# A change to a kernel

A Trainium2 kernel in raw Bass. Each change is traced through the code before it is run; then its result is given, and at the end why.

## The inputs

From the reference program:

~~~python
kernel_name = 'mk_conv_preact_d1_conv_nchw256_61aab5'
_drawn_inputs = setup_inputs
def setup_inputs(seed: int = 0):
    np.random.seed(seed)
    _w = jnp.asarray
    def _rec_inputs():
        import jax
        import jax.numpy as jnp
        _gk = jax.random.key(seed)
        x = -0.0002928 + 1 * jax.random.normal(jax.random.fold_in(_gk, 1), (4, 256, 64, 64), jnp.float32)
        return x
    x = _rec_inputs()
    def _L0_conv_setup():
        import jax, jax.numpy as jnp
        import numpy as np
        B, C, H, W = (4, 256, 64, 64)
        CQ = C // 4
        key = jax.random.key(seed)
        k1, k2, k3, k4, k5 = jax.random.split(key, 5)
        x = jax.random.normal(k1, (B, C, H, W), dtype=jnp.float32)
        Wq = jax.random.normal(k2, (CQ, C), dtype=jnp.float32) * (1.0 / np.sqrt(C))
        Wk = jax.random.normal(k3, (CQ, C), dtype=jnp.float32) * (1.0 / np.sqrt(C))
        Wv = jax.random.normal(k4, (C, C), dtype=jnp.float32) * (1.0 / np.sqrt(C))
        gamma = jax.random.normal(k5, (1,), dtype=jnp.float32)
        return {'x': x, 'Wq': Wq, 'Wk': Wk, 'Wv': Wv, 'gamma': gamma}
    _L0_conv_all = _L0_conv_setup()
    _L0_conv_in = {k: v for k, v in _L0_conv_all.items() if k in ('Wq', 'Wk', 'Wv', 'gamma', )}
    del _L0_conv_all
    return {
        "x": x,
        "L0_conv_Wq": _L0_conv_in["Wq"],
        "L0_conv_Wk": _L0_conv_in["Wk"],
        "L0_conv_Wv": _L0_conv_in["Wv"],
        "L0_conv_gamma": _L0_conv_in["gamma"],
    }
def setup_inputs(seed=0):
    import zlib
    import numpy as np
    out = dict(_drawn_inputs(seed))
    spreads = {}
    factors = {}
    for name, (base, spread) in spreads.items():
        noise = np.random.default_rng([zlib.crc32(name.encode()), seed]).standard_normal(out[name].shape)
        drawn = base * np.exp(spread * noise) if base else spread * noise
        out[name] = jnp.asarray(drawn.astype(out[name].dtype))
    for name, factor in factors.items():
        out[name] = (out[name] * factor).astype(out[name].dtype)
    return out
~~~

## The kernel

This version passes the check below. Parts that the changes do not touch are left out, as marked.

~~~python
import concourse.bass as bass
from concourse import mybir
from contextlib import ExitStack
def groupnorm_attention(nc, x, wqT, wkT, wvT, gamma, out):
    f32, f16, i32 = mybir.dt.float32, mybir.dt.float16, mybir.dt.int32
    ALU, ACT, AX = mybir.AluOpType, mybir.ActivationFunctionType, mybir.AxisListType
    BATCH, C, N = x.shape
    P = 128
    H = C // P
    CQ = wqT.shape[1]
    CH = 512
    NCH = N // CH
    T = N // P
    NPC = 4
    PC = N // NPC
    MT = CH // P
    GRP = 4
    RING = 2 * GRP
    VW = C + 2 + C
    VL0 = C + 2
    GN = 8
    NG = 32 // GN
    PROJ = NCH + T
# ... lines 24 to 31 stand in the diff
    xv = x.rearrange("b (h p) n -> b p h n", p=P)
    ov = out.rearrange("b (h p) n -> b p h n", p=P)
    with ExitStack() as ctx:
        def sb(name, shape, dt):
            return ctx.enter_context(nc.sbuf_tensor(name, shape, dt))
# ... lines 37 to 46 stand in the diff
        wqk = sb("wqk", [P, H, P], f32)
        wv = sb("wv", [P, H, C], f32)
        wqkh = sb("wqkh", [P, H, P], f16)
        wqkl = sb("wqkl", [P, H, P], f16)
        wvh = sb("wvh", [P, H, C], f16)
# ... lines 52 to 70 stand in the diff
        cm = sb("cm", [P, 32], f32)
        cv = sb("cv", [P, 32], f32)
        tm = sb("tm", [P, NG, GN], f32)
        tv = sb("tv", [P, NG, GN], f32)
        gmean = sb("gmean", [P, NG], f32)
        gvar = sb("gvar", [P, NG], f32)
        gr = sb("gr", [P, NG], f32)
        gt = sb("gt", [P, NG], f32)
        bm = sb("bm", [P, NG, GN], f32)
        br = sb("br", [P, NG, GN], f32)
        nmean = sb("nmean", [P, 32], f32)
        nrstd = sb("nrstd", [P, 32], f32)
        rscale = sb("rscale", [P, H], f32)
        rbias = sb("rbias", [P, H], f32)
        O = ctx.enter_context(nc.psum_tensor("O", [P, MT, 512], f32))
        S = ctx.enter_context(nc.psum_tensor("S", [P, 2, 512], f32))
        ST = ctx.enter_context(nc.psum_tensor("ST", [P, 2, 512], f32))
        w_in = sem("w_in")
# ... lines 89 to 94 stand in the diff
        w_split = sem("w_split")
        w_hi = sem("w_hi")
        xin_read = sem("xin_read")
        res_coefs = sem("res_coefs")
        coef_step = sem("coef_step")
        coefs_ready = sem("coefs_ready")
        x0_normal = sem("x0_normal")
        xn_ready = sem("xn_ready")
        xh_ready = sem("xh_ready")
        xl_ready = [sem("xl_ready0"), sem("xl_ready1")]
        xl_turn = sem("xl_turn")
# ... lines 106 to 117 stand in the diff
        o_ready = sem("o_ready")
        rden_ready = sem("rden_ready")
        osb_ready = sem("osb_ready")
        ot_ready = sem("ot_ready")
        res_ready = sem("res_ready")
        out_ready = sem("out_ready")
        block = ctx.enter_context(nc.Block())
        ds = bass.ds
        @block.sync
        def _(sp):
            for q in range(4):
                sp.dma_start(x0[:, :, q * N // 4:(q + 1) * N // 4],
                             xv[0, :, :, q * N // 4:(q + 1) * N // 4]).then_inc(x0_in[q], 16)
            sp.dma_start(wqk[:, :, 0:CQ], wqT.rearrange("(h p) q -> p h q", p=P)).then_inc(w_in, 16)
            sp.dma_start(wqk[:, :, CQ:P], wkT.rearrange("(h p) q -> p h q", p=P)).then_inc(w_in, 16)
            sp.dma_start(wv[:, :, :], wvT.rearrange("(h p) v -> p h v", p=P)).then_inc(w_in, 16)
            sp.dma_start(gam[:, :], gamma).then_inc(w_in, 16)
            with sp.Fori(0, BATCH) as b:
# ... lines 136 to 156 stand in the diff
                        sp.dma_start(ov[b, :, :, ds(j * CH, CH)], RES[:, :, :]).then_inc(out_stored, 16)
# ... lines 158 to 197 stand in the diff
                mm(O[:, i, 0:C + 1], ph, V[:, ds(t * VW, C + 1)], start=first, stop=False)
# ... lines 199 to 259 stand in the diff
                    pe.wait_ge(osb_ready, c * MT + i + 1)
                    for h in range(H):
# ... lines 262 to 268 stand in the diff
                    for k in range(MT):
                        i = MT * r + k
                        n = ds(i * CH, CH)
                        for h in range(H):
                            pe.wait_ge(xl_ready[h], b * NPC + 2 * r + k // 2 + 1)
                        pe.wait_ge(proj_bank_free, b * PROJ + i + 1)
                        for h in range(H):
                            mm(O[:, k, :], wqkh[:, h, :], XH[:, h, n], start=h == 0, stop=False)
                            mm(O[:, k, :], wqkl[:, h, :], XH[:, h, n], start=False, stop=False)
                            m = mm(O[:, k, :], wqkh[:, h, :], XL[:, h, n], start=False, stop=h == H - 1)
                        m.then_inc(proj_ready, 1)
                def values(i, k, lag):
                    pe.wait_ge(proj_bank_free, b * PROJ + NCH + i + MT - lag + 1)
                    for h in range(H):
                        xh, xl = XH[:, h, ds(i * P, P)], XL[:, h, ds(i * P, P)]
                        mm(O[:, k, 0:C], xh, wvh[:, h, :], start=h == 0, stop=False)
                        mm(O[:, k, 0:C], xh, wvl[:, h, :], start=False, stop=False)
                        m = mm(O[:, k, 0:C], xl, wvh[:, h, :], start=False, stop=h == H - 1)
                    m.then_inc(proj_ready, 1)
                for half in range(2):
                    with pe.Fori(half * NCH // 2, (half + 1) * NCH // 2) as r:
                        for k in range(MT):
# ... lines 291 to 354 stand in the diff
            for q in range(NPC):
                act.wait_ge(x0_normal, q + 1)
                for h in range(H):
                    nc.scalar.copy(XH[:, h, q * PC:(q + 1) * PC], x0[:, h, q * PC:(q + 1) * PC]).then_inc(xh_ready, 1)
            with act.Fori(0, BATCH) as b:
                def round_values(i, k):
                    act.wait_ge(proj_ready, b * PROJ + NCH + i + 1)
                    nc.scalar.copy(V[:, ds(i * VW, C)], O[:, k, 0:C]).then_inc(proj_hi, 1)
                with act.Fori(0, NCH // MT) as r:
                    for k in range(MT):
                        i = MT * r + k
                        n = ds(i * CH, CH)
                        act.wait_ge(proj_ready, b * PROJ + i + 1)
# ... lines 368 to 384 stand in the diff
                    chunk(b, j, True, True)
                chunk(b, NCH - 1, False, True)
        @block.vector
        def _(dve):
            ve = nc.vector
            def stepper(n, before):
                done = [before]
                def step(ins):
                    done[0] += 1
                    ins.then_inc(coef_step, 1)
                    dve.wait_ge(coef_step, n * COEF + done[0])
                return step, done
            def group_variances(n):
                step, done = stepper(n, 0)
                for h in range(H):
                    last = ve.bn_aggr(mv[:, h, :], stats[:, h, :, :].rearrange("p a b -> p (a b)"))
                step(last)
                ve.tensor_copy(cm[:, 0:H], mv[:, :, 0])
                step(ve.tensor_copy(cv[:, 0:H], mv[:, :, 1]))
                flat = "p a b -> p (a b)"
                ve.transpose(tm[:, :, :].rearrange(flat), cm[:, :])
                step(ve.transpose(tv[:, :, :].rearrange(flat), cv[:, :]))
                step(ve.tensor_reduce(gmean[:, :], tm[:, :, :], axis=AX.X, op=ALU.add))
                step(ve.tensor_scalar(gmean[:, :], gmean[:, :], 1.0 / GN, None, ALU.mult))
                spread = gmean[:, :].unsqueeze(2).to_broadcast([P, NG, GN])
                ve.tensor_copy(bm[:, :, :], spread)
                step(ve.tensor_tensor(tm[:, :, :], tm[:, :, :], spread, ALU.subtract))
                step(ve.tensor_tensor(tm[:, :, :], tm[:, :, :], tm[:, :, :], ALU.mult))
                step(ve.tensor_tensor(tv[:, :, :], tv[:, :, :], tm[:, :, :], ALU.add))
                step(ve.tensor_reduce(gvar[:, :], tv[:, :, :], axis=AX.X, op=ALU.add))
                step(ve.tensor_scalar(gvar[:, :], gvar[:, :], 1.0 / GN, EPS, ALU.mult, ALU.add))
                assert done[0] == COEF_VAR
            def inverse_roots(n):
# ... lines 418 to 420 left out
                                      ALU.logical_shift_right))
                step(ve.tensor_scalar(gr[:, :].bitcast(i32), gt[:, :].bitcast(i32), -1.0, float(RSQRT_GUESS),
                                      ALU.mult, ALU.add))
                for _ in range(3):
                    step(ve.scalar_tensor_tensor(gt[:, :], gr[:, :], -0.5, gr[:, :], ALU.mult, ALU.mult))
                    step(ve.tensor_tensor(gt[:, :], gt[:, :], gvar[:, :], ALU.mult))
                    step(ve.scalar_tensor_tensor(gr[:, :], gt[:, :], 1.5, gr[:, :], ALU.add, ALU.mult))
                ve.transpose(nmean[:, :], bm[:, :, :].rearrange(flat))
                step(ve.tensor_copy(br[:, :, :], gr[:, :].unsqueeze(2).to_broadcast([P, NG, GN])))
                assert done[0] == COEF
# ... lines 431 to 493 stand in the diff
                    dve.wait_ge(rden_ready, c * MT + i + 1)
# ... lines 495 to 511 stand in the diff
            ve.memset(rden[:, 3:4], 0.0).then_inc(out_ready, 2)
            for q in range(NPC):
                dve.wait_ge(x0_in[q], 16)
                for a in range(q * PC // CH, (q + 1) * PC // CH):
                    for h in range(H):
                        last = ve.bn_stats(stats[:, h, a, :], x0[:, h, a * CH:(a + 1) * CH])
            last.then_inc(xin_read, 1)
            dve.wait_ge(xin_read, 2)
            group_variances(0)
            inverse_roots(0)
            dve.wait_ge(coefs_ready, 1)
            for q in range(NPC + 1):
                if q < NPC:
                    for h in range(H):
                        last = normalise(x0[:, h, q * PC:(q + 1) * PC], x0[:, h, q * PC:(q + 1) * PC], h)
                    last.then_inc(x0_normal, 1)
                if q > 0:
                    dve.wait_ge(xh_ready, 2 * q)
                    cols = slice((q - 1) * PC, q * PC)
                    ve.tensor_tensor(XL[:, 0, cols], x0[:, 0, cols], XH[:, 0, cols],
                                     ALU.subtract).then_inc(xl_ready[0], 1)
                if q == 0:
                    dve.wait_ge(w_hi, 1)
                    ve.tensor_tensor(wqkl[:, :, :], wqk[:, :, :], wqkh[:, :, :], ALU.subtract).then_inc(w_split, 1)
                    ve.tensor_tensor(wvl[:, :, :], wv[:, :, :], wvh[:, :, :], ALU.subtract).then_inc(w_split, 1)
            with dve.Fori(0, BATCH) as b:
                def split_values(i, k):
                    dve.wait_ge(proj_hi, b * PROJ + NCH + i + 1)
                    ve.tensor_tensor(V[:, ds(i * VW + VL0, C)], O[:, k, 0:C], V[:, ds(i * VW, C)],
                                     ALU.subtract).then_inc(proj_bank_free, 1)
                with dve.Fori(0, NCH // MT) as r:
                    for k in range(MT):
# ... lines 544 to 565 stand in the diff
                                        ALU.mult, ALU.mult).then_inc(res_coefs, 1)
                with dve.Fori(0, NPC) as j:
                    chunk(b, j, True, False)
                chunk(b, NPC, True, True, coefs=True)
                with dve.Fori(NPC + 1, NCH - 1) as j:
                    chunk(b, j, True, True)
                chunk(b, NCH - 1, False, True)
def kernel(**inputs):
    import numpy as np
# ... lines 575 to 592 left out
~~~

## The check

Each version is built for the chip and then run in the instruction-level simulator with its race detector on. The run must end, and the outputs must be finite and agree with the reference within bounds. A version can fail by a data race, a semaphore race, a deadlock, NaN or inf, wrong values, a read of memory that it has not written, or a refusal by the build. The simulator fills memory that was never written with NaN and refuses most reads of bytes that still belong to an earlier tile.

## Change 1, to the kernel above

~~~diff
--- before.py
+++ after.py
@@ -24,8 +24,8 @@
     VR = 3
     EPS = 1e-5
     SHIFT = 8.0
-    ROWM = 64.0
     RSQRT_GUESS = 0x5F3759DF
+    DSUB = 2
     COEF = 22
     COEF_VAR = 10
     assert 2 * CQ == P and C == H * P and T == 32 and NCH == 8 and T == VR * NCH + 8
@@ -37,10 +37,8 @@
         def sem(name):
             return ctx.enter_context(nc.semaphore(name))
         F1 = sb("F1", [P, N], f16)
-        F2 = sb("F2", [P, N], f16)
         G1 = sb("G1", [P, N], f16)
-        G2 = sb("G2", [P, N], f16)
-        FL = sb("FL", [CQ, N], f16)
+        FGL = sb("FGL", [P, N], f16)
         V = sb("V", [P, T * VW], f16)
         XH = sb("XH", [P, H, N], f16)
         XL = sb("XL", [P, H, N], f16)
@@ -52,19 +50,19 @@
         wvl = sb("wvl", [P, H, C], f16)
         gam = sb("gam", [P, 1], f32)
         ident = sb("ident", [P, P], f32)
-        ident16 = sb("ident16", [P, P], f16)
-        PF = sb("PF", [P, RING, CH], f32)
+        ones = sb("ones", [P, P], f32)
+        SC = sb("SC", [P, T * CH], f32)
         PH = sb("PH", [P, RING, CH], f16)
         PL = sb("PL", [P, RING, CH], f16)
         OSB = sb("OSB", [P, MT, C], f32)
         RES = sb("RES", [P, H, CH], f32)
-        x0 = sb("x0", [P, H, N], f32)
+        x0 = SC[:, 0:H * N].rearrange("p (h n) -> p h n", h=H)
         xin = sb("xin", [P, H, PC], f32)
         xin_res = sb("xin_res", [P, H, CH], f32)
-        XNF = sb("XNF", [P, H, PC], f32)
-        mx = sb("mx", [P, MT, NCH], f32)
+        MX = sb("MX", [P, CH], f32)
         mxc = sb("mxc", [P, MT], f32)
-        mpair = sb("mpair", [P, MT, 2], f16)
+        diag = sb("diag", [P, MT, P], f32)
+        MB = sb("MB", [P, CH], f32)
         rden = sb("rden", [P, MT], f32)
         stats = sb("stats", [P, H, NCH, 6], f32)
         mv = sb("mv", [P, H, 2], f32)
@@ -89,6 +87,7 @@
         x0_in = [sem(f"x0_in{i}") for i in range(4)]
         xin_in = sem("xin_in")
         res_in = sem("res_in")
+        fl_moved = [sem("fl_moved0"), sem("fl_moved1")]
         fg_moved = [sem("fg_moved0"), sem("fg_moved1")]
         out_stored = sem("out_stored")
         consts = sem("consts")
@@ -106,12 +105,18 @@
         proj_ready = sem("proj_ready")
         proj_hi = sem("proj_hi")
         proj_bank_free = sem("proj_bank_free")
-        st_ready = sem("st_ready")
-        st_bank_free = sem("st_bank_free")
-        max_step = sem("max_step")
-        mpair_ready = sem("mpair_ready")
-        mrow_psum = sem("mrow_psum")
-        mrow_ready = sem("mrow_ready")
+        store_turn = sem("store_turn")
+        s_stored = sem("s_stored")
+        s_maxed = sem("s_maxed")
+        maxt_ready = sem("maxt_ready")
+        mxc_ready = sem("mxc_ready")
+        diag_ready = sem("diag_ready")
+        mb_psum = sem("mb_psum")
+        mb_ready = sem("mb_ready")
+        sub_turn = sem("sub_turn")
+        sub_first = sem("sub_first")
+        sub_ready = sem("sub_ready")
+        weighed = sem("weighed")
         s_ready = sem("s_ready")
         exp_done = sem("exp_done")
         pl_ready = sem("pl_ready")
@@ -136,21 +141,20 @@
                 for half in range(2):
                     sp.wait_ge(proj_bank_free, b * PROJ + 4 + 4 * (half + 1))
                     cols = slice(half * N // 2, (half + 1) * N // 2)
-                    sp.dma_start(F1[CQ:P, cols], FL[:, cols]).then_inc(fg_moved[half], 16)
-                    sp.dma_start(F2[CQ:P, cols], F1[0:CQ, cols]).then_inc(fg_moved[half], 16)
+                    sp.dma_start(F1[CQ:P, cols], FGL[0:CQ, cols]).then_inc(fl_moved[half], 16)
                     sp.dma_start(G1[0:CQ, cols], G1[CQ:P, cols]).then_inc(fg_moved[half], 16)
+                    sp.wait_ge(fl_moved[half], 16 * (b + 1))
+                    sp.dma_start(FGL[0:CQ, cols], FGL[CQ:P, cols]).then_inc(fg_moved[half], 16)
                 after = sp.snap((b + 1) % BATCH)
                 for norm in range(2):
                     with sp.Fori(norm * NPC, (norm + 1) * NPC) as j:
                         c = b * NCH + j
+                        split = sp.snap(b * NPC + (j if norm else NPC))
+                        read = sp.snap(b * NPC + (NPC if norm else j) + 2)
                         sp.wait_ge(res_ready, 2 * c + 1)
                         sp.dma_start(xin_res[:, :, :], xv[b, :, :, ds(j * CH, CH)]).then_inc(res_in, 16)
-                        if norm:
-                            sp.wait_ge(xin_read, b * NPC + NPC + 2)
-                            sp.wait_ge(xn_ready, b * NPC + j - NPC + 1)
-                        else:
-                            sp.wait_ge(xn_ready, b * NPC + 1)
-                            sp.wait_ge(xin_read, b * NPC + j + 2)
+                        sp.wait_ge(xin_read, read)
+                        sp.wait_ge(xl_ready[1], split)
                         sp.dma_start(xin[:, :, :],
                                      xv[after, :, :, ds((j - norm * NPC) * PC, PC)]).then_inc(xin_in, 16)
                         sp.wait_ge(out_ready, 2 * c + 4)
@@ -158,40 +162,44 @@
             sp.wait_ge(out_stored, 16 * BATCH * NCH + 1)
         @block.gpsimd
         def _(pool):
-            pool.memset(F2[0:CQ, :], 0.0).then_inc(consts, 1)
-            pool.memset(G2[0:CQ, :], 0.0).then_inc(consts, 1)
             pool.memset(V[:, :].rearrange("p (t w) -> p t w", w=VW)[:, :, C:C + 1], 1.0).then_inc(consts, 1)
+            pool.memset(ones[:, :], 1.0).then_inc(consts, 1)
             pool.memset(ident[:, :], 0.0).then_inc(consts, 1)
-            pool.memset(ident16[:, :], 0.0).then_inc(consts, 1)
-            pool.wait_ge(consts, 5)
-            pool.memset(F2[0:2, :], 1.0).then_inc(consts, 1)
-            pool.wait_ge(consts, 6)
-            pool.memset(F2[0:1, :], ROWM).then_inc(consts, 1)
-            for m in (ident, ident16):
-                pool.affine_select(out=m[:, :], in_=m[:, :], compare_op=ALU.not_equal, fill=1.0,
-                                   base=0, pattern=[[-1, P]], channel_multiplier=1).then_inc(consts, 1)
+            pool.wait_ge(consts, 3)
+            pool.affine_select(out=ident[:, :], in_=ident[:, :], compare_op=ALU.not_equal, fill=1.0,
+                               base=0, pattern=[[-1, P]], channel_multiplier=1).then_inc(consts, 1)
             for q in range(NPC):
                 pool.wait_ge(xh_ready, 2 * q + 2)
                 cols = slice(q * PC, (q + 1) * PC)
                 pool.tensor_tensor(XL[:, 1, cols], x0[:, 1, cols], XH[:, 1, cols], ALU.subtract).then_inc(xl_ready[1], 1)
-            with pool.Fori(1, BATCH + 1) as b:
-                with pool.Fori(0, NPC) as j:
-                    for h in range(H):
-                        pool.wait_ge(xh_ready, 2 * (b * NPC + j) + h + 1)
-                        pool.sem_inc(xl_turn, 1)
-                        cols = ds(j * PC, PC)
-                        pool.tensor_tensor(XL[:, h, cols], XNF[:, h, :], XH[:, h, cols],
-                                           ALU.subtract).then_inc(xl_ready[h], 1)
+            def low_input(b, piece):
+                for h in range(H):
+                    pool.wait_ge(xh_ready, 2 * (NPC * (b + 1) + piece) + h + 1)
+                    pool.sem_inc(xl_turn, 1)
+                    cols = ds(piece * PC, PC)
+                    pool.tensor_tensor(XL[:, h, cols], xin[:, h, :], XH[:, h, cols],
+                                       ALU.subtract).then_inc(xl_ready[h], 1)
+            def subtract_maxima(c):
+                pool.wait_ge(mb_ready, c + 1)
+                pool.sem_inc(sub_turn, 1)
+                for t in range(DSUB, T):
+                    tile = SC[:, t * CH:(t + 1) * CH]
+                    pool.tensor_tensor(tile, tile, MB[:, :], ALU.subtract).then_inc(sub_ready, 1)
+            with pool.Fori(0, BATCH) as b:
+                with pool.Fori(0, NPC + 1) as j:
+                    subtract_maxima(b * NCH + j)
+                with pool.Fori(NPC + 1, NCH) as j:
+                    subtract_maxima(b * NCH + j)
+                    low_input(b, j - NPC - 1)
+                low_input(b, NPC - 1)
         @block.tensor
         def _(pe):
             mm = nc.tensor.matmul
-            def transposed_scores(j, i, q, sigma, bank):
-                pe.wait_ge(st_bank_free, sigma + 1)
-                mm(ST[:, bank, :], G1[:, ds(j * CH + i * P, P)], F1[:, ds(q * CH, CH)],
-                   start=True, stop=True).then_inc(st_ready, 1)
-            def scores(j, t, bank):
+            def scores(j, c, t, bank):
+                pe.wait_ge(s_stored, c * T + t + 1)
+                pe.wait_ge(s_maxed, c * T + t + 1)
                 mm(S[:, bank, :], F1[:, ds(t * P, P)], G1[:, ds(j * CH, CH)], start=True, stop=False)
-                mm(S[:, bank, :], F2[:, ds(t * P, P)], G2[:, ds(j * CH, CH)],
+                mm(S[:, bank, :], F1[0:CQ, ds(t * P, P)], FGL[0:CQ, ds(j * CH, CH)],
                    start=False, stop=True).then_inc(s_ready, 1)
             def weigh(t, slot, i, first=False, last=False):
                 ph = PH[:, slot, i * P:(i + 1) * P]
@@ -199,61 +207,70 @@
                 mm(O[:, i, 0:C], ph, V[:, ds(t * VW + VL0, C)], start=False, stop=False)
                 return mm(O[:, i, 0:C + 1], PL[:, slot, i * P:(i + 1) * P], V[:, ds(t * VW, C + 1)],
                           start=False, stop=last)
-            def maxima_to_rows(c):
-                pe.wait_ge(mpair_ready, c + 1)
+            def transpose_maxima(c, outputs):
+                pe.wait_ge(out_ready, 2 * outputs + 2)
+                pe.wait_ge(s_maxed, c * T + T + 2)
                 for i in range(MT):
-                    m = mm(ST[0:2, 0, i * P:(i + 1) * P], mpair[:, i, :], ident16[:, :], start=True, stop=True)
-                m.then_inc(mrow_psum, 1)
-            def group(j, c, g, half, first=False, st=0):
+                    m = nc.tensor.transpose(ST[:, 0, i * P:(i + 1) * P], MX[:, i * P:(i + 1) * P], ident[:, :])
+                m.then_inc(maxt_ready, 1)
+            def spread_maxima(c):
+                pe.wait_ge(diag_ready, c + 1)
+                mm(ST[:, 1, :], ones[:, :], diag[:, :, :].rearrange("p i n -> p (i n)"),
+                   start=True, stop=True).then_inc(mb_psum, 1)
+            def group(j, c, g, half, ahead, first=False):
                 for k in range(GRP):
                     t = GRP * g + k
-                    tau = c * T + t
-                    pe.wait_ge(exp_done, tau + GRP - 1)
-                    scores(j, t + GRP, k % 2)
-                    pe.wait_ge(pl_ready, tau + 1)
+                    for n, (s, bank) in enumerate(ahead[k]):
+                        if n == 0:
+                            scores(j + 1, c + 1, s, bank)
+                    pe.wait_ge(pl_ready, c * T + t + 1)
                     for i in range(MT):
                         if not (first and k == 0 and i == 0):
-                            weigh(t, half * GRP + k, i, first=first and k == 0)
-                        if first and st and k == 0 and i % 2:
-                            pe.wait_ge(out_ready, 2 * c + 1 + i // 2)
-                        if st == 2 and i % 2:
-                            w = 2 * k + i // 2
-                            transposed_scores(j + 1, w % MT, 2 * g + w // MT,
-                                              (c + 1) * T + 2 * t + i // 2, i // 2)
-                        if st == 1 and i == 1:
-                            transposed_scores(j + 1, k, g + 2, (c + 1) * T + RING + t, k % 2)
+                            w = weigh(t, half * GRP + k, i, first=first and k == 0)
+                        if i == 1:
+                            for s, bank in ahead[k][1:]:
+                                scores(j + 1, c + 1, s, bank)
+                    w.then_inc(weighed, 1)
             def first_weights(c):
                 pe.wait_ge(pl_ready, c * T + 1)
                 weigh(0, 0, 0, first=True)
             def chunk(b, j, more):
                 c = b * NCH + j
-                group(j, c, 0, 0, first=True, st=2 * more)
-                group(j, c, 1, 1, st=2 * more)
+                none = [[]] * GRP
+                group(j, c, 0, 0, [[(k, k % 2)] for k in range(GRP)] if more else none, first=True)
+                group(j, c, 1, 1, [[(GRP + 2 * k, 0), (GRP + 2 * k + 1, 1)] for k in range(GRP)] if more else none)
                 with pe.Fori(1, T // RING - 1) as p:
-                    group(j, c, 2 * p, 0, st=1 * more)
-                    group(j, c, 2 * p + 1, 1, st=1 * more)
+                    for half in range(2):
+                        g = 2 * p + half
+                        group(j, c, g, half, [[(GRP * g + GRP + k, k % 2)] for k in range(GRP)] if more else none)
                 for k in range(GRP):
                     t = T - RING + k
-                    if more and k == 2:
-                        maxima_to_rows(c + 1)
-                    pe.wait_ge(exp_done, c * T + t + GRP - 1)
-                    scores(j, t + GRP, k % 2)
+                    if more and k < 3:
+                        scores(j + 1, c + 1, T - GRP + (0, 1, 3)[k], (0, 1, 1)[k])
+                    if more and k == 3:
+                        transpose_maxima(c + 1, c)
                     pe.wait_ge(pl_ready, c * T + t + 1)
                     for i in range(MT):
-                        weigh(t, k, i)
+                        w = weigh(t, k, i)
+                        if more and k == 1 and i == 1:
+                            scores(j + 1, c + 1, T - GRP + 2, 0)
+                    w.then_inc(weighed, 1)
                 for i in range(MT):
                     for k in range(GRP):
                         t = T - GRP + k
                         if i == 0:
                             pe.wait_ge(pl_ready, c * T + t + 1)
                         w = weigh(t, GRP + k, i, last=k == GRP - 1)
+                        if i == MT - 1 and k < GRP - 1:
+                            w.then_inc(weighed, 1)
                     w.then_inc(o_ready, 1)
-                    if more:
-                        if i == 0:
-                            pe.wait_ge(mrow_ready, c + 2)
-                        pe.wait_ge(exp_done, c * T + T + i - 1)
-                        scores(j + 1, i, i % 2)
-                pe.wait_ge(out_ready, 2 * c + 2)
+                    if more and i == 0:
+                        spread_maxima(c + 1)
+                if more:
+                    pe.wait_ge(mb_ready, c + 2)
+                    pe.wait_ge(sub_first, DSUB * (c + 2))
+                else:
+                    pe.wait_ge(out_ready, 2 * c + 2)
                 for i in range(MT):
                     if more and i == MT - 1:
                         first_weights(c + 1)
@@ -262,7 +279,7 @@
                         m = nc.tensor.transpose(ST[:, h, i * P:(i + 1) * P], OSB[:, i, h * P:(h + 1) * P],
                                                 ident[:, :])
                 m.then_inc(ot_ready, 1)
-            pe.wait_ge(consts, 9)
+            pe.wait_ge(consts, 4)
             pe.wait_ge(w_split, 2)
             with pe.Fori(0, BATCH) as b:
                 with pe.Fori(0, NCH // MT) as r:
@@ -291,64 +308,86 @@
                             if k < VR:
                                 values(VR * r + k, k, VR)
                             if k == 0:
-                                pe.wait_ge(out_ready, 2 * NCH * b + 2)
-                                pe.wait_ge(fg_moved[half], 48 * (b + 1))
-                            transposed_scores(0, k, r, b * NCH * T + MT * r + k, k % 2)
+                                pe.wait_ge(fg_moved[half], 32 * (b + 1))
+                            scores(0, b * NCH, MT * r + k, k % 2)
                 for i in range(4):
                     values(VR * NCH + i, i, VR)
-                maxima_to_rows(b * NCH)
-                for k in range(GRP):
-                    if k % 2 == 0:
-                        values(VR * NCH + 4 + k, k, MT)
-                        values(VR * NCH + 5 + k, k + 1, MT)
-                    if k == 0:
-                        pe.wait_ge(mrow_ready, b * NCH + 1)
-                    if k >= 2:
-                        pe.wait_ge(exp_done, b * NCH * T + k - 1)
-                    if k == GRP - 1:
-                        pe.wait_ge(proj_bank_free, (b + 1) * PROJ + MT)
-                    scores(0, k, k % 2)
+                transpose_maxima(b * NCH, b * NCH)
+                values(VR * NCH + 4, 0, MT)
+                values(VR * NCH + 5, 1, MT)
+                spread_maxima(b * NCH)
+                values(VR * NCH + 6, 2, MT)
+                values(VR * NCH + 7, 3, MT)
+                pe.wait_ge(proj_bank_free, (b + 1) * PROJ + MT)
                 first_weights(b * NCH)
                 with pe.Fori(0, NCH - 1) as j:
                     chunk(b, j, True)
                 chunk(b, NCH - 1, False)
         @block.scalar
         def _(act):
-            def exps(c, g, half, k):
-                act.wait_ge(s_ready, c * T + GRP * g + k + 1)
-                slot = half * GRP + k
-                nc.scalar.activation(PH[:, slot, :], S[:, k % 2, :], ACT.Exp, bias=SHIFT)
-                nc.scalar.activation(PF[:, slot, :], S[:, k % 2, :], ACT.Exp, bias=SHIFT).then_inc(exp_done, 1)
+            def exps(c, t, slot):
+                act.wait_ge(weighed, c * T + t + 1)
+                tile = SC[:, ds(t * CH, CH)]
+                nc.scalar.activation(PH[:, slot, :], tile, ACT.Exp, bias=SHIFT)
+                nc.scalar.activation(tile, tile, ACT.Exp, bias=SHIFT).then_inc(exp_done, 1)
+            def store(c, t, bank, used=True):
+                if used:
+                    act.wait_ge(pl_ready, (c - 1) * T + t + 1)
+                act.wait_ge(s_ready, c * T + t + 1)
+                act.sem_inc(store_turn, 1)
+                nc.scalar.activation(SC[:, ds(t * CH, CH)], S[:, bank, :], ACT.Copy).then_inc(s_stored, 1)
+            def later_exps(c, t, slot):
+                act.wait_ge(sub_ready, (T - DSUB) * c + t - DSUB + 2)
+                exps(c, t, slot)
+            def copy_maxima(c):
+                act.wait_ge(sub_ready, (T - DSUB) * c + 1)
+                act.wait_ge(mb_psum, c + 1)
+                nc.scalar.copy(MB[:, :], ST[:, 1, :]).then_inc(mb_ready, 1)
+            def first_exps(c, t):
+                if t < DSUB:
+                    act.wait_ge(sub_first, DSUB * c + t + 1)
+                    exps(c, t, t)
+                else:
+                    later_exps(c, t, t)
             def chunk(b, j, more, norm):
                 c = b * NCH + j
                 for k in range(GRP):
-                    exps(c, 1, 1, k)
+                    later_exps(c, GRP + k, GRP + k)
+                    if more:
+                        store(c + 1, k, k % 2)
+                for k in range(GRP):
+                    later_exps(c, RING + k, k)
+                    if more:
+                        store(c + 1, GRP + 2 * k, 0)
+                    if k == GRP - 1:
+                        later_exps(c, RING + GRP, GRP)
+                    if more:
+                        store(c + 1, GRP + 2 * k + 1, 1)
                 with act.Fori(1, T // RING - 1) as p:
-                    for k in range(GRP):
-                        exps(c, 2 * p, 0, k)
-                    for k in range(GRP):
-                        exps(c, 2 * p + 1, 1, k)
-                for k in range(GRP):
-                    exps(c, NCH - 2, 0, k)
-                for k in range(GRP):
-                    exps(c, NCH - 1, 1, k)
+                    for k in range(RING):
+                        later_exps(c, RING * p + GRP + 1 + k, (GRP + 1 + k) % RING)
+                        if more:
+                            store(c + 1, RING * p + GRP + k, k % 2)
+                for k in range(GRP):
+                    if k < GRP - 1:
+                        later_exps(c, T - GRP + 1 + k, GRP + 1 + k)
+                    if more:
+                        store(c + 1, T - GRP + k, k % 2)
+                act.wait_ge(res_coefs, b + 1)
+                act.wait_ge(res_in, 16 * (c + 1))
+                act.wait_ge(out_stored, 16 * c + 1)
+                for h in range(H):
+                    nc.scalar.activation(RES[:, h, :], xin_res[:, h, :], ACT.Identity,
+                                         scale=rscale[:, h:h + 1], bias=rbias[:, h:h + 1]).then_inc(res_ready, 1)
                 if more:
-                    act.wait_ge(mrow_psum, c + 2)
-                    nc.scalar.copy(G2[0:2, ds((j + 1) * CH, CH)], ST[0:2, 0, :]).then_inc(mrow_ready, 1)
-                for k in range(GRP):
-                    if k < 2:
-                        if k == 0:
-                            act.wait_ge(res_coefs, b + 1)
-                            act.wait_ge(res_in, 16 * (c + 1))
-                            act.wait_ge(out_stored, 16 * c + 1)
-                        nc.scalar.activation(RES[:, k, :], xin_res[:, k, :], ACT.Identity,
-                                             scale=rscale[:, k:k + 1], bias=rbias[:, k:k + 1]).then_inc(res_ready, 1)
-                    elif norm:
+                    copy_maxima(c + 1)
+                for k in range(GRP):
+                    if norm and k >= 2:
                         if k == 2:
                             act.wait_ge(xn_ready, b * NPC + j - NPC + 2)
-                        nc.scalar.copy(XH[:, k - 2, ds((j - NPC) * PC, PC)], XNF[:, k - 2, :]).then_inc(xh_ready, 1)
-                    if more:
-                        exps(c + 1, 0, 0, k)
+                        nc.scalar.copy(XH[:, k - 2, ds((j - NPC) * PC, PC)], xin[:, k - 2, :]).then_inc(xh_ready, 1)
+                    if more:
+                        first_exps(c + 1, k)
             act.wait_ge(w_in, 64)
             nc.scalar.copy(wqkh[:, :, :], wqk[:, :, :])
             nc.scalar.copy(wvh[:, :, :], wv[:, :, :]).then_inc(w_hi, 1)
@@ -368,17 +407,20 @@
                         nc.scalar.copy(F1[0:CQ, n], O[0:CQ, k, :])
                         nc.scalar.copy(G1[CQ:P, n], O[CQ:P, k, :]).then_inc(proj_hi, 1)
                 with act.Fori(0, NCH) as r:
-                    for k in range(VR):
-                        round_values(VR * r + k, k)
+                    for k in range(MT):
+                        if k < VR:
+                            round_values(VR * r + k, k)
+                        store(b * NCH, MT * r + k, k % 2, used=False)
                 for i in range(4):
                     round_values(VR * NCH + i, i)
-                act.wait_ge(mrow_psum, b * NCH + 1)
-                nc.scalar.copy(G2[0:2, 0:CH], ST[0:2, 0, :]).then_inc(mrow_ready, 1)
-                for k in range(GRP):
-                    if k % 2 == 0:
-                        round_values(VR * NCH + 4 + k, k)
-                        round_values(VR * NCH + 5 + k, k + 1)
-                    exps(b * NCH, 0, 0, k)
+                round_values(VR * NCH + 4, 0)
+                round_values(VR * NCH + 5, 1)
+                copy_maxima(b * NCH)
+                round_values(VR * NCH + 6, 2)
+                first_exps(b * NCH, 0)
+                round_values(VR * NCH + 7, 3)
+                for k in range(1, GRP):
+                    first_exps(b * NCH, k)
                 with act.Fori(0, NPC) as j:
                     chunk(b, j, True, False)
                 with act.Fori(NPC, NCH - 1) as j:
@@ -431,63 +473,78 @@
                 ve.transpose(nrstd[:, :], br[:, :, :].rearrange(flat)).then_inc(coefs_ready, 1)
             def normalise(dst, src, h):
                 return ve.tensor_scalar(dst, src, nmean[:, h:h + 1], nrstd[:, h:h + 1], ALU.subtract, ALU.mult)
-            def maxima(i, q, sigma, bank):
-                dve.wait_ge(st_ready, sigma + 1)
-                ve.tensor_reduce(mx[:, i, ds(q, 1)], ST[:, bank, :], axis=AX.X, op=ALU.max).then_inc(st_bank_free, 1)
-            def max_pair(c):
-                dve.wait_ge(st_bank_free, 2 + (c + 1) * T)
-                ve.tensor_reduce(mxc[:, :], mx[:, :, :], axis=AX.X, op=ALU.max).then_inc(max_step, 1)
-                dve.wait_ge(max_step, 2 * c + 1)
-                ve.tensor_scalar(mpair[:, :, 0], mxc[:, :], -1.0 / ROWM, None, ALU.mult).then_inc(max_step, 1)
-                dve.wait_ge(max_step, 2 * c + 2)
-                ve.scalar_tensor_tensor(mpair[:, :, 1], mpair[:, :, 0], -ROWM, mxc[:, :],
-                                        ALU.mult, ALU.subtract).then_inc(mpair_ready, 1)
-            def low_part(c, g, half, k):
-                dve.wait_ge(exp_done, c * T + GRP * g + k + 1)
-                slot = half * GRP + k
-                ve.tensor_tensor(PL[:, slot, :], PF[:, slot, :], PH[:, slot, :], ALU.subtract).then_inc(pl_ready, 1)
+            def maximum(c, t, bank, first=False):
+                dve.wait_ge(s_ready, c * T + t + 1)
+                if first:
+                    ve.tensor_copy(MX[:, :], S[:, bank, :]).then_inc(s_maxed, 1)
+                else:
+                    dve.wait_ge(s_maxed, c * T + t + 2)
+                    ve.tensor_tensor(MX[:, :], S[:, bank, :], MX[:, :], ALU.max).then_inc(s_maxed, 1)
+            def max_diagonals(c):
+                dve.wait_ge(maxt_ready, c + 1)
+                ve.tensor_reduce(mxc[:, :], ST[:, 0, :].rearrange("p (i n) -> p i n", n=P), axis=AX.X,
+                                 op=ALU.max).then_inc(mxc_ready, 1)
+                dve.wait_ge(mxc_ready, c + 1)
+                ve.tensor_tensor(diag[:, :, :], ident[:, :].unsqueeze(1).to_broadcast([P, MT, P]),
+                                 mxc[:, :].unsqueeze(2).to_broadcast([P, MT, P]),
+                                 ALU.mult).then_inc(diag_ready, 1)
+            def subtract_first(c):
+                dve.wait_ge(s_stored, c * T + T + 2)
+                dve.wait_ge(mb_psum, c + 1)
+                for t in range(DSUB):
+                    tile = SC[:, t * CH:(t + 1) * CH]
+                    ve.tensor_tensor(tile, tile, ST[:, 1, :], ALU.subtract).then_inc(sub_first, 1)
+            def low_part(c, t, slot):
+                dve.wait_ge(exp_done, c * T + t + 1)
+                ve.tensor_tensor(PL[:, slot, :], SC[:, ds(t * CH, CH)], PH[:, slot, :],
+                                 ALU.subtract).then_inc(pl_ready, 1)
+            def piece_statistics(j, a):
+                for h in range(H):
+                    last = ve.bn_stats(stats[:, h, ds(2 * j + a, 1), :], xin[:, h, a * CH:(a + 1) * CH])
+                return last
             def chunk(b, j, more, norm, coefs=False):
                 c = b * NCH + j
-                for g in range(2):
-                    for k in range(GRP):
-                        w = 2 * (GRP * g + k)
+                for k in range(GRP):
+                    low_part(c, GRP + k, GRP + k)
+                    if more:
+                        maximum(c + 1, k, k % 2, first=k == 0)
+                if coefs:
+                    group_variances(b + 1)
+                for k in range(GRP):
+                    low_part(c, RING + k, k)
+                    if more:
+                        maximum(c + 1, GRP + 2 * k, 0)
+                    if k == GRP - 1:
+                        low_part(c, RING + GRP, GRP)
+                    if more:
+                        maximum(c + 1, GRP + 2 * k + 1, 1)
+                with dve.Fori(1, T // RING - 1) as p:
+                    for k in range(RING):
+                        low_part(c, RING * p + GRP + 1 + k, (GRP + 1 + k) % RING)
                         if more:
-                            maxima(w % MT, w // MT, (c + 1) * T + w, 0)
-                        low_part(c, g + 1, (g + 1) % 2, k)
-                        if more:
-                            maxima(w % MT + 1, w // MT, (c + 1) * T + w + 1, 1)
-                with dve.Fori(1, T // RING - 1) as p:
-                    for half in range(2):
-                        g = 2 * p + half
-                        for k in range(GRP):
-                            if more:
-                                maxima(k, g + 2, (c + 1) * T + RING + GRP * g + k, k % 2)
-                            low_part(c, g + 1, 1 - half, k)
+                            maximum(c + 1, RING * p + GRP + k, k % 2)
+                if not norm:
+                    dve.wait_ge(xin_in, 16 * (c + 1))
+                    piece_statistics(j, 0)
+                for k in range(GRP):
+                    if k < GRP - 1:
+                        low_part(c, T - GRP + 1 + k, GRP + 1 + k)
+                    if more:
+                        maximum(c + 1, T - GRP + k, k % 2)
                 if more:
-                    max_pair(c + 1)
-                n = NPC * (b + 1) + j - NPC
-                for k in range(GRP):
-                    if coefs and k == 0:
-                        dve.wait_ge(xin_read, NPC * b + 2 + NPC)
-                    if coefs and k == 1:
-                        group_variances(b + 1)
-                    if coefs and k == GRP - 1:
+                    max_diagonals(c + 1)
+                if norm:
+                    if coefs:
                         inverse_roots(b + 1)
-                    low_part(c, NCH - 1, 1, k)
-                    if k == (GRP - 1 if norm else 0):
-                        dve.wait_ge(xin_in, 16 * (c + 1))
-                    if k in (0, GRP - 1) and not norm:
-                        a = k // (GRP - 1)
-                        for h in range(H):
-                            last = ve.bn_stats(stats[:, h, ds(2 * j + a, 1), :], xin[:, h, a * CH:(a + 1) * CH])
-                        if a == 1:
-                            last.then_inc(xin_read, 1)
-                    if k == GRP - 1 and norm:
-                        dve.wait_ge(coefs_ready, b + 2)
-                        dve.wait_ge(xl_ready[1], n)
-                        for h in range(H):
-                            last = normalise(XNF[:, h, :], xin[:, h, :], h)
-                        last.then_inc(xn_ready, 1)
+                    dve.wait_ge(coefs_ready, b + 2)
+                    dve.wait_ge(xin_in, 16 * (c + 1))
+                    for h in range(H):
+                        last = normalise(xin[:, h, :], xin[:, h, :], h)
+                    last.then_inc(xn_ready, 1)
+                else:
+                    piece_statistics(j, 1).then_inc(xin_read, 1)
+                if more:
+                    subtract_first(c + 1)
                 for i in range(MT):
                     dve.wait_ge(o_ready, c * MT + i + 1)
                     ve.reciprocal(rden[:, i:i + 1], O[:, i, C:C + 1]).then_inc(rden_ready, 1)
@@ -495,17 +552,18 @@
                     ve.tensor_scalar(OSB[:, i, :], O[:, i, 0:C], rden[:, i:i + 1], gam[:, :],
                                      ALU.mult, ALU.mult).then_inc(osb_ready, 1)
                     if more and i < MT - 1:
-                        low_part(c + 1, 0, 0, i)
+                        low_part(c + 1, i, i)
                 dve.wait_ge(res_ready, 2 * c + 3)
                 dve.wait_ge(ot_ready, c + 1)
                 for h in range(H):
                     ve.tensor_tensor(RES[:, h, :], ST[:, h, :], RES[:, h, :], ALU.add).then_inc(out_ready, 1)
                 if more:
-                    low_part(c + 1, 0, 0, MT - 1)
-            ve.memset(cm[:, :], 0.0).then_inc(st_bank_free, 1)
-            ve.memset(cv[:, :], 1.0).then_inc(st_bank_free, 1)
-            for k in range(MT):
-                ve.memset(mpair[:, k, :], 0.0).then_inc(proj_bank_free, 1)
+                    low_part(c + 1, MT - 1, MT - 1)
+            ve.memset(cm[:, :], 0.0).then_inc(s_stored, 2)
+            ve.memset(cv[:, :], 1.0).then_inc(s_maxed, 2)
+            ve.memset(mxc[:, 0:1], 0.0).then_inc(proj_bank_free, MT)
+            ve.memset(mxc[:, 1:2], 0.0).then_inc(weighed, RING)
+            ve.memset(mxc[:, 2:3], 0.0).then_inc(sub_ready, 1)
             ve.memset(gmean[:, :], 0.0).then_inc(xn_ready, 1)
             for k, credited in enumerate((xin_read, res_ready, out_stored)):
                 ve.memset(rden[:, k:k + 1], 0.0).then_inc(credited, 1)
@@ -544,22 +602,27 @@
                         i = MT * r + k
                         n = ds(i * CH, CH)
                         dve.wait_ge(proj_hi, b * PROJ + i + 1)
-                        ve.tensor_tensor(FL[:, n], O[0:CQ, k, :], F1[0:CQ, n], ALU.subtract)
-                        ve.tensor_tensor(G2[CQ:P, n], O[CQ:P, k, :], G1[CQ:P, n],
+                        ve.tensor_tensor(FGL[0:CQ, n], O[0:CQ, k, :], F1[0:CQ, n], ALU.subtract)
+                        ve.tensor_tensor(FGL[CQ:P, n], O[CQ:P, k, :], G1[CQ:P, n],
                                          ALU.subtract).then_inc(proj_bank_free, 1)
-                with dve.Fori(0, NCH) as r:
+                def first_maxima(r, first):
                     for k in range(MT):
-                        maxima(k, r, b * NCH * T + MT * r + k, k % 2)
                         if k < VR:
                             split_values(VR * r + k, k)
-                max_pair(b * NCH)
+                        maximum(b * NCH, MT * r + k, k % 2, first=first and k == 0)
+                first_maxima(0, True)
+                with dve.Fori(1, NCH) as r:
+                    first_maxima(r, False)
+                max_diagonals(b * NCH)
                 for i in range(4):
                     split_values(VR * NCH + i, i)
-                for k in range(GRP):
-                    if k % 2 == 0:
-                        split_values(VR * NCH + 4 + k, k)
-                        split_values(VR * NCH + 5 + k, k + 1)
-                    low_part(b * NCH, 0, 0, k)
+                split_values(VR * NCH + 4, 0)
+                split_values(VR * NCH + 5, 1)
+                subtract_first(b * NCH)
+                split_values(VR * NCH + 6, 2)
+                split_values(VR * NCH + 7, 3)
+                for k in range(GRP):
+                    low_part(b * NCH, k, k)
                 dve.wait_ge(coefs_ready, b + 1)
                 ve.tensor_scalar(rscale[:, :], nrstd[:, 0:H], 1.0, None, ALU.add)
                 ve.scalar_tensor_tensor(rbias[:, :], nmean[:, 0:H], -1.0, nrstd[:, 0:H],
~~~

### Trace

1. Hunks in order.
- Constants: ROWM goes, DSUB = 2 comes.
- SBUF: F2, G2, FL, ident16, PF, XNF, mx and mpair go. FGL, ones, SC, MX, diag and MB come. x0 becomes a view of SC tiles 0 to 15.
- Semaphores: st_*, max_step, mpair_ready and mrow_* go.
- sync: F1, G1 and FGL moves; new waits for reloading xin.
- gpsimd: memsets of V's ones, ones and ident; low_input; subtract_maxima on SC tiles 2 to 31.
- tensor: scores one chunk ahead, transpose_maxima, spread_maxima, increments of weighed.
- scalar: store of S into SC, exps from SC, copy_maxima into MB.
- vector: maximum, max_diagonals, subtract_first, low_part from SC; in-place normalise of xin; initial credits.

2. Space per partition, in KiB: F1, G1, FGL 24; V 32.125; XH, XL 32; weights 6; ident and ones 1; SC 64; PH and PL 16; OSB and RES 8; xin and xin_res 12; MX, diag, MB 6. The sum is 201.125, plus under 3 of small tensors. The same sum for the passing version's large tensors is 202.875, so the total shrinks. Closed.

3. Does SC overwrite x0 too early? The first `store(b * NCH, ...)` waits for `s_ready`. Its matmul follows every F and G projection on the tensor queue, and those waited for both `xl_ready` semaphores up to 4. The subtractions reading x0 have finished. Closed by `pe.wait_ge(xl_ready[h], b * NPC + 2 * r + k // 2 + 1)`.

4. FGL[0:CQ] holds F's low part, then G's. The second move waits `sp.wait_ge(fl_moved[half], 16 * (b + 1))`, so the first has landed. Scores wait for fg_moved 32 * (b + 1), the full count of two DMAs per half. Half 0 serves t = 0..15 and columns 0..2047; half 1 serves t = 16..31. The K = 64 matmul starts both operands at partition 0. Closed.

5. S banks: s_stored and s_maxed have credit 2, and scores of tile t need c*T + t + 1, hence tile t-2 stored and maxed. The issue order is 0..3, 4..11, 12..27, then 28 (bank 0), 29 (1), 30 (0), 31 (1). Parity holds throughout.

6. Are two readers of one S bank a fault? `store` on scalar and `maximum` on vector both wait for s_ready, neither waits for the other's read of the tile, and both read the same bank. The Trainium skill's PSUM page says two engines reading one bank × quadrant at once collide on silicon. No bytes are written by either, so these are not a conflicting pair of values; whether the race detector reports read against read is not shown. This stays a possible fault.

7. MX and the maxima: the running max self-waits on s_maxed. transpose_maxima waits `s_maxed, c * T + T + 2`, which is all 32 tiles plus the credit 2. `out_ready, 2 * outputs + 2` means that the previous chunk's reads of ST ended. MX is rewritten only after max_diagonals waited for maxt_ready. diag uses ident and mxc, both in SBUF. Closed.

8. Pool subtraction: sub_ready has credit 1 and 30 increments per chunk. later_exps waits 30*c + t - 2 + 2 = 30*c + t, so t = 2 needs 30c + 2: the credit and one tile. t = 31 needs 30c + 31, all of them. Counts agree. sub_first gives 2 per chunk against DSUB*c + t + 1. Closed.

9. Does weighed also balance? `exps` waits `act.wait_ge(weighed, c * T + t + 1)`, which assumes 32 increments per chunk plus the credit `then_inc(weighed, RING)` of 8. Increments per chunk on tensor:
- groups 0 and 1: 4 + 4.
- `pe.Fori(1, T // RING - 1)`: p = 1, 2, two halves of 4: 16.
- the T - RING loop: 4.
- the last group: `if i == MT - 1 and k < GRP - 1:` gives k = 0, 1, 2: 3.
The final w, at k = 3, i = 3, gets `w.then_inc(o_ready, 1)` only. That is 31, not 32. No other increment of weighed exists; the tail of chunk is fully printed and increments only ot_ready.

10. Effect of the shortage: before chunk c the count is 8 + 31c. exps(c, t) needs 32c + t + 1, hence tiles 0 to t - 8 + c of chunk c weighed. At c = 0 that is t - 8, as a ring of 8 requires. At c = 1 it is t - 7: exps(1, 7) needs 40, the count is 39, and tile 0 of chunk 1 must be weighed. That still happens, so the early chunks merely run tighter.

11. Chunk c = 4: exps(4, 7) needs 136; 8 + 124 = 132, so tiles 0 to 3. Tensor weighs these while asking only for next-chunk scores 0 to 3, for which stores 0 and 1 suffice. Those follow exps 4 and 5, which need tiles 0 and 1. In group 1, tile 4 asks for score 5, needing store 3, which follows exps 7: available. Later, exps 9 needs tile 5, whose score 7 needs store 5, issued before exps 9. It passes there.

12. Chunk c = 5: exps(5, 7) needs 168; 8 + 155 = 163, so five tiles, 0 to 4, must be weighed. Tensor at group 1, k = 0 issues scores(6, 4) (store 2 is there, after exps 6, which needs tiles 0 to 3). It weighs i = 0 and 1 of tile 4, then meets scores(6, 5) through `if i == 1:`. This waits s_stored ≥ 6*32 + 6 = 198, i.e. store of tile 3 of chunk 6 with the credit 2. Scalar's order is `later_exps(c, GRP + k, GRP + k)` then `store(c + 1, k, k % 2)`, so store 3 follows exps(5, 7). That waits for tile 4's weighed, attached to its i = 3 matmul behind the blocked scores. Tensor and scalar wait on each other.

13. Could the hardware queue free it? No: the wait on the tensor queue stands before the i = 2 and 3 matmuls in program order, and the skill gives matmuls program order. No other engine increments weighed or s_stored after the start. Even were this passed, c = 8 needs tile 0 weighed before its own exp.

14. Remaining places: the xin reload waits for xin_read and xl_ready[1], and Pool issues h = 1 after h = 0. fg_moved and consts (4 increments, wait 4) agree.

15. The drift in weighed is certain on every schedule and stops the run in the sixth chunk of batch 0. The unordered PSUM reads of step 6 come earlier, but count only if read against read is reported. The forecast is a deadlock between tensor and scalar.

Verdict before the run: it deadlocks (chance of passing: 4 in 100).

### Result

The version failed with a data race.

~~~text
PsumBankConflict: PSUM bank conflict (core 0): Activation READ(S) and the earlier DVE READ(S) both use PSUM bank 4, partitions 0-31, and nothing orders them: the earlier instruction is DVE instruction #86 and engine Activation is only synchronized with DVE instructions through #80.
Prior Instruction I-4112 : DVE TensorCopy wait:S[s_ready]>=R[DVE_tmp_4109] out=[dt.float32@MX_set:[[512, 128], [1, 512]]] in=[dt.float32@S_set:[[1024, 128], [1, 512]]]  update:S[s_maxed]++1
Current Instruction I-2431 : ACT Activation out=[dt.float32@SC_set:R[Activation_tmp_2429][[16384, 128], [1, 512]]] in=[dt.float32@S_set:[[1024, 128], [1, 512]], 0, 1, 0] func=ActivationFunctionType.Copy  update:S[s_stored]++1
~~~

## Why change 1 failed

Another version passed the same check. Against the failing version (the hunks that bear on the fault; 7 others are left out):

~~~diff
--- before.py
+++ after.py
@@ -197,7 +197,6 @@
             mm = nc.tensor.matmul
             def scores(j, c, t, bank):
                 pe.wait_ge(s_stored, c * T + t + 1)
-                pe.wait_ge(s_maxed, c * T + t + 1)
                 mm(S[:, bank, :], F1[:, ds(t * P, P)], G1[:, ds(j * CH, CH)], start=True, stop=False)
                 mm(S[:, bank, :], F1[0:CQ, ds(t * P, P)], FGL[0:CQ, ds(j * CH, CH)],
                    start=False, stop=True).then_inc(s_ready, 1)
@@ -268,7 +267,6 @@
                         spread_maxima(c + 1)
                 if more:
                     pe.wait_ge(mb_ready, c + 2)
-                    pe.wait_ge(sub_first, DSUB * (c + 2))
                 else:
                     pe.wait_ge(out_ready, 2 * c + 2)
                 for i in range(MT):
@@ -278,6 +276,8 @@
                     for h in range(H):
                         m = nc.tensor.transpose(ST[:, h, i * P:(i + 1) * P], OSB[:, i, h * P:(h + 1) * P],
                                                 ident[:, :])
+                        if (i, h) == (0, 0):
+                            m.then_inc(weighed, 1)
                 m.then_inc(ot_ready, 1)
             pe.wait_ge(consts, 4)
             pe.wait_ge(w_split, 2)
@@ -473,13 +473,14 @@
                 ve.transpose(nrstd[:, :], br[:, :, :].rearrange(flat)).then_inc(coefs_ready, 1)
             def normalise(dst, src, h):
                 return ve.tensor_scalar(dst, src, nmean[:, h:h + 1], nrstd[:, h:h + 1], ALU.subtract, ALU.mult)
-            def maximum(c, t, bank, first=False):
-                dve.wait_ge(s_ready, c * T + t + 1)
+            def maximum(c, t, first=False):
+                dve.wait_ge(s_stored, c * T + t + 3)
+                tile = SC[:, ds(t * CH, CH)]
                 if first:
-                    ve.tensor_copy(MX[:, :], S[:, bank, :]).then_inc(s_maxed, 1)
+                    ve.tensor_copy(MX[:, :], tile).then_inc(s_maxed, 1)
                 else:
-                    dve.wait_ge(s_maxed, c * T + t + 2)
-                    ve.tensor_tensor(MX[:, :], S[:, bank, :], MX[:, :], ALU.max).then_inc(s_maxed, 1)
+                    dve.wait_ge(s_maxed, c * T + t)
+                    ve.tensor_tensor(MX[:, :], tile, MX[:, :], ALU.max).then_inc(s_maxed, 1)
             def max_diagonals(c):
                 dve.wait_ge(maxt_ready, c + 1)
                 ve.tensor_reduce(mxc[:, :], ST[:, 0, :].rearrange("p (i n) -> p i n", n=P), axis=AX.X,
@@ -489,11 +490,10 @@
                                  mxc[:, :].unsqueeze(2).to_broadcast([P, MT, P]),
                                  ALU.mult).then_inc(diag_ready, 1)
             def subtract_first(c):
-                dve.wait_ge(s_stored, c * T + T + 2)
-                dve.wait_ge(mb_psum, c + 1)
+                dve.wait_ge(mb_ready, c + 1)
                 for t in range(DSUB):
                     tile = SC[:, t * CH:(t + 1) * CH]
-                    ve.tensor_tensor(tile, tile, ST[:, 1, :], ALU.subtract).then_inc(sub_first, 1)
+                    ve.tensor_tensor(tile, tile, MB[:, :], ALU.subtract).then_inc(sub_first, 1)
             def low_part(c, t, slot):
                 dve.wait_ge(exp_done, c * T + t + 1)
                 ve.tensor_tensor(PL[:, slot, :], SC[:, ds(t * CH, CH)], PH[:, slot, :],
@@ -609,7 +609,7 @@
                     for k in range(MT):
                         if k < VR:
                             split_values(VR * r + k, k)
-                        maximum(b * NCH, MT * r + k, k % 2, first=first and k == 0)
+                        maximum(b * NCH, MT * r + k, first=first and k == 0)
                 first_maxima(0, True)
                 with dve.Fori(1, NCH) as r:
                     first_maxima(r, False)
~~~

`store` (scalar) and `maximum` (vector) read the same S bank, and both wait for `s_ready`. Nothing orders one against the other.

Recounting from the printed code pins the pair to tile 0 of chunk 0. The vector queue issues 68 instructions before its batch loop, if the omitted start of `inverse_roots` holds one instruction. Sixteen FGL subtractions and one `split_values` make 85, so the `tensor_copy` into MX is #86. Scalar's bound of #80 comes from `values(0, 0, VR)`: it waits `proj_bank_free` 10, of which MT = 4 is credit, so six pairs, 68 + 12. O fills banks 0 to 3, so S bank 0 is PSUM bank 4.

The rule is on the Trainium skill's PSUM page: no two engines may be in one bank × quadrant at once, "reads against reads included". The message applies the same rule.

The repair makes `maximum` wait `dve.wait_ge(s_stored, c * T + t + 3)` and read the SC tile, leaving scalar the only reader of S. `subtract_first` likewise takes MB after `mb_ready`, where it had read ST[:, 1, :] beside `copy_maxima`. That is a cure.

A chip would be harmed where the reads overlap: the page measured ScalarE-read with VectorE-read raising the error on 20 of 20 executes, mostly with wrong data.

The trace in hindsight. Step 6 found the exact pair but left it at "a possible fault", reasoning: "No bytes are written by either, so these are not a conflicting pair of values". The same PSUM page says that reads against reads collide and return wrong data, and the result files the PSUM bank conflict as a data race. Nothing further was needed. The pair is unordered from the first tile, well ahead of chunk 5, so step 15 ranked it wrongly.

The counts in steps 9, 10 and 12 hold on recount, though not run: 31 increments of `weighed` per chunk, 163 against the 168 that exps(5, 7) needs, and scores(6, 5) needing `s_stored` 198 while store 3 stands behind that exp. But step 11's "It passes there" looks only as far as exps 9, and step 15's "sixth chunk" is one chunk late. In chunk 4, exps(4, 29) needs 158 against 132 at the chunk's start, hence tiles 0 to 25 weighed. Tile 25's increment stands behind scores(5, 30), which needs store 28, and scalar issues store 28 after exps(4, 29). The passing version removes this second fault by adding `if (i, h) == (0, 0):` with `m.then_inc(weighed, 1)`, the thirty-second increment.

The other pair, `copy_maxima` against `subtract_first` on ST[:, 1, :], was also unordered and is also gone.

To carry over. When a change gives a PSUM tile a second reader on another engine, look for a semaphore between the two readers themselves; waiting on the same matmul does not order them, and the bank rule includes reads against reads.
